# A change to a kernel

A Trainium2 kernel in raw Bass. Each change is traced through the code before it is run; then its result is given, and at the end why.

## The inputs

From the reference program:

~~~python
kernel_name = 'mk_cond_resid_d4_seqx_r4_e9dcd7'
~~~

The reference program's inputs, by name, type and shape:

~~~text
x: float32 [128, 64, 256]
itok_B_0_7: int32 [128]
condB_deltat: float32 [128]
itok_B_0_63: int32 [128]
L0_cond_weight: float32 [8, 256, 256]
L0_cond_bias: float32 [8, 256]
L1_cond_amplitudes: float32 [64]
L1_cond_frequencies: float32 [64]
L2_cond_W: float32 [64, 256, 256]
L2_cond_b: float32 [64, 256]
L3_cond_wi: float32 [1024, 256]
L3_cond_wo: float32 [256, 1024]
L3_cond_common_wi_a: float32 [16, 256]
L3_cond_common_wi_b: float32 [1024, 16]
L3_cond_common_wo_a: float32 [16, 1024]
L3_cond_common_wo_b: float32 [256, 16]
L3_cond_experts_wi_a: float32 [8, 16, 256]
L3_cond_experts_wi_b: float32 [8, 1024, 16]
L3_cond_experts_wo_a: float32 [8, 16, 1024]
L3_cond_experts_wo_b: float32 [8, 256, 16]
~~~

## The kernel

This version passes the check below. Parts that the changes do not touch are left out, as marked.

~~~python
from contextlib import ExitStack
import numpy as np
import concourse.bass as bass
from concourse import mybir
FP32 = mybir.dt.float32
F32R = mybir.dt.float32r
BF16 = mybir.dt.bfloat16
I32 = mybir.dt.int32
ALU = mybir.AluOpType
ACT = mybir.ActivationFunctionType
P = 128
BATCH, SEQ, D = 128, 64, 256
F = 1024
EXPERTS, RANK = 8, 16
CATEGORIES = 64
SPG = 4
GT = SPG * SEQ
GROUPS = BATCH // SPG
TILES = GT // P
HALVES = D // P
FT = F // P
PAIRS = FT // 2
PARTS = 3
PRODUCTS = [(2, 0), (0, 2), (1, 1), (1, 0), (0, 1), (0, 0)]
STACK_ROW = {(0, 2): 0, (1, 1): 16, (0, 1): 32, (2, 0): 48, (1, 0): 64, (0, 0): 80}
STACK_LOWS, STACK_MIDS, STACK_ROWS = 16, 48, 96
ALPHA = 2.0
REST_PLACES = 3
def spread_constants():
    spread = np.zeros((4 * RANK, STACK_ROWS), np.float32)
    for row in STACK_ROW.values():
        for r in range(RANK):
            spread[r::RANK, row + r] = 1.0
    return spread
def number_constants():
    return np.arange(P, dtype=np.float32).reshape(P, 1)
def cond_resid_kernel(nc, x, experts, delta_t, cats, w0, b0, amplitudes, frequencies, w2, b2, wi, wo,
                      common_wi_a, common_wi_b, common_wo_a, common_wo_b,
                      experts_wi_a, experts_wi_b, experts_wo_a, experts_wo_b,
                      identity, spread, numbers, out):
    x_rows = x.rearrange("b s d -> (b s) d").rearrange("(q t p) d -> q p t d", t=TILES, p=P)
    out_rows = out.rearrange("b s d -> (b s) d").rearrange("(q t p) d -> q p t d", t=TILES, p=P)
    parts_dram = nc.dram_tensor("parts_scratch", (PARTS, EXPERTS * RANK, F + D), BF16, kind="Internal").ap()
    rotation_dram = nc.dram_tensor("rotation_scratch", (2, BATCH * SEQ), FP32, kind="Internal").ap()
    ctx = ExitStack()
    with ctx:
        def sb(name, shape, dtype=FP32, stack=ctx):
            return stack.enter_context(nc.sbuf_tensor(name, shape, dtype))
        def sem(name):
            return ctx.enter_context(nc.semaphore(name))
        ident = sb("ident", [P, P])
        numbers_sb = sb("numbers_sb", [P, 1])
        wi_hi, wi_lo = (sb(f"wi_{n}", [P, HALVES, F], F32R) for n in ("hi", "lo"))
        wo_hi, wo_lo = (sb(f"wo_{n}", [P, FT, D], F32R) for n in ("hi", "lo"))
        factors = sb("factors", [P, EXPERTS, FT + HALVES, 2 * RANK], F32R)
        w0_parts = sb("w0_parts", [P, EXPERTS, PARTS, HALVES * D], BF16)
        lora_stack = sb("lora_stack", [P, EXPERTS, F + D], BF16)
        spread_sb = sb("spread_sb", [4 * RANK, STACK_ROWS], F32R)
        bias = sb("bias", [P, 2 * HALVES, BATCH])
        index_given = sb("index_given", [1, 2, BATCH], I32)
        index = sb("index", [1, 2, BATCH], I32)
        x_sb = sb("x_sb", [P, TILES, D])
        x_rest = sb("x_rest", [P, HALVES, GT])
        y2 = sb("y2", [P, 2, HALVES, GT])
        rotation = sb("rotation", [P, 2, GT])
        w2_raw = sb("w2_raw", [P, SPG, HALVES * D])
        factors_stage = sb("factors_stage", [P, SPG, FT + HALVES, 2 * RANK], F32R)
        y2_pair = sb("y2_pair", [P, HALVES, 2, GT], F32R)
        scratch = ExitStack()
        wi_nat = sb("wi_nat", [P, FT, D], FP32, scratch)
        w0_nat = sb("w0_nat", [P, EXPERTS, HALVES, D], FP32, scratch)
        ib_nat = sb("ib_nat", [P, FT, P], FP32, scratch)
        ob_nat = sb("ob_nat", [P, HALVES, P], FP32, scratch)
        cia = sb("cia", [RANK, D], FP32, scratch)
        cib_nat = sb("cib_nat", [P, FT, RANK], FP32, scratch)
        cob_nat = sb("cob_nat", [P, HALVES, RANK], FP32, scratch)
        cia2 = sb("cia2", [RANK, D], FP32, scratch)
        cib_t = sb("cib_t", [RANK, F], FP32, scratch)
        b0_nat = sb("b0_nat", [EXPERTS, D], FP32, scratch)
        b2_nat = sb("b2_nat", [CATEGORIES, D], FP32, scratch)
        index_all = sb("index_all", [CATEGORIES, 2, BATCH], I32, scratch)
        index_f = sb("index_f", [CATEGORIES, 2, BATCH], FP32, scratch)
        one_hot = sb("one_hot", [CATEGORIES, 2, BATCH], FP32, scratch)
        wo_nat = sb("wo_nat", [P, HALVES, F], FP32, scratch)
        ia_nat = sb("ia_nat", [P, D], FP32, scratch)
        oa_nat = sb("oa_nat", [P, F], FP32, scratch)
        coa2 = sb("coa2", [RANK, F], FP32, scratch)
        cob_t = sb("cob_t", [RANK, D], FP32, scratch)
        coa = sb("coa", [RANK, F], FP32, scratch)
        rest = sb("rest", [P, REST_PLACES, 512], FP32, scratch)
        rot = sb("rot", [P, 14, SEQ], FP32, scratch)
        dt_sb = sb("dt_sb", [P, 1], FP32, scratch)
        spread_in = sb("spread_in", [4 * RANK, STACK_ROWS], FP32, scratch)
        lora_parts = sb("lora_parts", [P, PARTS, F + D], BF16, scratch)
        scratch.close()
        w0_stage = sb("w0_stage", [P, SPG, PARTS, HALVES * D], BF16)
        w2_parts = sb("w2_parts", [P, SPG, PARTS, HALVES * D], BF16)
        x_parts = sb("x_parts", [P, PARTS, HALVES, GT], BF16)
        x_bias = sb("x_bias", [P, HALVES, GT])
        y0 = sb("y0", [P, HALVES, GT])
        y0_cos = sb("y0_cos", [P, HALVES, GT])
        y0_sin = sb("y0_sin", [P, HALVES, GT])
        y1 = sb("y1", [P, HALVES, GT])
        y1_rest = sb("y1_rest", [P, HALVES, GT])
        y1_parts = sb("y1_parts", [P, PARTS, HALVES, GT], BF16)
        y1_bias = sb("y1_bias", [P, HALVES, GT])
        low = sb("low", [2 * RANK, GT])
        low_pair = sb("low_pair", [4 * RANK, GT], F32R)
        stack_rest = sb("stack_rest", [P, GT])
        stack = sb("stack", [P, GT], BF16)
        y3 = sb("y3", [P, HALVES, GT])
        ib_stage = sb("ib_stage", [P, SPG, F], BF16)
        ob_stage = sb("ob_stage", [P, SPG, D], BF16)
        hid_pair = sb("hid_pair", [P, FT, 2, GT], F32R)
        out_sb = sb("out_sb", [P, TILES, D])
        banks = [ctx.enter_context(nc.psum_tensor(f"bank{n}", [P, 512], FP32)) for n in range(8)]
        def halves(bank):
            return bank[:, :].rearrange("p (h t) -> p h t", h=HALVES)
        turn_bank = banks[0]
        front_bank = banks[1]
        hidden_banks = banks[2:6]
        out_bank = banks[6]
        low_bank = banks[7]
        stack_bank = low_bank[0:STACK_ROWS, 0:GT]
        in_ident = sem("in_ident")
        in_index = sem("in_index")
        index_ready = sem("index_ready")
        in_rot = sem("in_rot")
        in_ia = sem("in_ia")
        in_oa = sem("in_oa")
        in_lora_b = sem("in_lora_b")
        in_common = sem("in_common")
        in_wi = [sem("in_wi0"), sem("in_wi1")]
        in_wo = sem("in_wo")
        in_bias = sem("in_bias")
        in_numbers = sem("in_numbers")
        in_spread = sem("in_spread")
        in_w0 = [sem(f"in_w0_{i}") for i in range(EXPERTS)]
        rot_step = sem("rot_step")
        rot_sines = sem("rot_sines")
        rot_angles = sem("rot_angles")
        rot_trig = sem("rot_trig")
        rot_saved = sem("rot_saved")
        spread_ready = sem("spread_ready")
        parts_saved = sem("parts_saved")
        in_stack = sem("in_stack")
        hot_cast = sem("hot_cast")
        hot_done = sem("hot_done")
        cia_scaled = sem("cia_scaled")
        coa_scaled = sem("coa_scaled")
        pre_full = sem("pre_full")
        pre_high = sem("pre_high")
        pre_rest = sem("pre_rest")
        pre_mid = sem("pre_mid")
        pre_low = sem("pre_low")
        x_in = sem("x_in")
        rotation_in = sem("rotation_in")
        w2_in = [sem(f"w2_in{s}") for s in range(SPG)]
        out_stored = sem("out_stored")
        x_turned = sem("x_turned")
        l0_full = sem("l0_full")
        l2_full = sem("l2_full")
        low1_full = sem("low1_full")
        low2_full = sem("low2_full")
        spread1_full = sem("spread1_full")
        spread2_full = sem("spread2_full")
        hidden_full = [sem(f"hidden_full{k}") for k in range(PAIRS)]
        out_full = sem("out_full")
        out_turned = sem("out_turned")
        x_high = sem("x_high")
        x_rested = sem("x_rested")
        x_biased = sem("x_biased")
        x_mid = sem("x_mid")
        x_split = sem("x_split")
        y0_done = sem("y0_done")
        y0_cos_done = sem("y0_cos_done")
        y0_sin_done = sem("y0_sin_done")
        y1_done = sem("y1_done")
        y1_high = sem("y1_high")
        y1_rested = sem("y1_rested")
        y1_mid = sem("y1_mid")
        y1_split = sem("y1_split")
        y1_biased = sem("y1_biased")
# ... lines 184 to 205 left out
        JOBS = []
        W0, WI, WO = ([(how, name, n) for n in range(count)] for how, name, count in
                      ((SPLIT3, "w0", EXPERTS), (SPLIT2, "wi", 4), (SPLIT2, "wo", FT // 2)))
        JOBS += [W0[0], (COPY, "cib", 0), W0[1], (COPY, "cib", 1), (COPY, "cob", 0)]
        JOBS += [WI[0], W0[2], WI[1], W0[3], WI[2], W0[4], WI[3], W0[5], (COPY, "bias", 0), W0[6], W0[7]]
        JOBS += [(SPLIT3, "ib", 0), (SPLIT3, "ib", 1), (SPLIT3, "ob", 0)]
        EARLY = len(JOBS)
        JOBS += [WO[0], WO[1], WO[2], WO[3], (SPLIT2, "oa", 0), (SPLIT2, "oa", 1), (SPLIT2, "ia", 0)]
        JOB_BANK = [j % 8 if j < 16 else 2 + (j - 16) % 6 for j in range(len(JOBS))]
        def job(name, n=0):
            return [i for i, (_, *which) in enumerate(JOBS) if which == [name, n]][0]
        THREES = [j for j in range(len(JOBS)) if JOBS[j][0] == SPLIT3]
        RESTS = [sum(JOBS[i][0] != COPY for i in range(j + 1)) for j in range(len(JOBS))]
        MID_LAG, LOW_LAG = 1, 2
        def job_views(j):
            how, name, n = JOBS[j]
            bank = banks[JOB_BANK[j]]
            if name == "w0":
# ... lines 224 to 248 left out
        SP, SCALAR, VECTOR = mybir.EngineType.SP, mybir.EngineType.Activation, mybir.EngineType.DVE
        def job_rest(j):
            columns = D if JOBS[j][1] == "ob" else 512
            return rest[:, THREES.index(j) % REST_PLACES, 0:columns]
        def group_indices(engine, which, q):
            _, values = nc.values_load_multi_w_load_instructions(
                index[0:1, which, bass.ds(SPG * q, SPG)], engines=(engine,), min_val=0,
                max_val=(EXPERTS, CATEGORIES)[which] - 1,
                skip_runtime_bounds_check_because="VectorE clamped the indices to this range")
            return values
        block = ctx.enter_context(nc.Block())
        @block.sync
        def _(sp):
            def load_w0(e):
                sp.dma_start(w0_nat[:, e], w0[e].rearrange("(h p) d -> p h d", p=P)).then_inc(in_w0[e], 16)
            def load_lora_b(nat, factors, t):
                sp.dma_start(nat[:, t, :].rearrange("p (e r) -> p e r", e=EXPERTS),
                             factors[:, P * t:P * (t + 1), :].rearrange("e p r -> p e r")).then_inc(in_lora_b, 16)
            def load_wi(half):
                t = slice(4 * half, 4 * half + 4)
                sp.dma_start(wi_nat[:, t], wi.rearrange("(t p) d -> p t d", p=P)[:, t]).then_inc(in_wi[half], 16)
# ... lines 270 to 299 left out
            def load_w2(q, s, category):
                sp.dma_start(w2_raw[:, s, :].rearrange("p (h d) -> p h d", h=HALVES),
                             w2[bass.ds(category, 1)].rearrange("o (h p) d -> p (o h) d", p=P)
                             ).then_inc(w2_in[s], 16)
            def load_rotation(q):
                sp.dma_start(rotation[:], rotation_dram[:, bass.ds(GT * q, GT)].partition_broadcast(P)
                             ).then_inc(rotation_in, 16)
            def load_x(q):
                sp.wait_ge(x_turned, q)
                sp.dma_start(x_sb[:], x_rows[bass.ds(q, 1)].rearrange("o p t d -> p (o t) d")).then_inc(x_in, 16)
            sp.wait_ge(index_ready, 1)
            categories = group_indices(SP, 1, 0)
            for s in range(SPG):
                load_w2(0, s, categories[s])
# ... lines 314 to 319 left out
            sp.wait_ge(pre_high, job("ob") + 1)
            sp.wait_ge(pre_mid, len(THREES))
            sp.wait_ge(pre_low, len(THREES))
            sp.dma_start(parts_dram.rearrange("q p c -> p q c"), lora_parts[:]).then_inc(parts_saved, 16)
            sp.wait_ge(parts_saved, 16)
# ... lines 325 to 327 left out
            def load_categories(q):
                categories = group_indices(SP, 1, q)
                for s in range(SPG):
                    sp.wait_ge(w2_split[s], q)
                    load_w2(q, s, categories[s])
            def load_factors(q):
                sp.wait_ge(y0_sin_done, q)
                load_rotation(q)
            def store(g):
                sp.wait_ge(out_taken, g + 2)
                sp.dma_start(out_rows[bass.ds(g, 1)].rearrange("o p t d -> p (o t) d"), out_sb[:]
                             ).then_inc(out_stored, 16)
# ... lines 340 to 353 left out
        def _(pool):
            steps = [0]
            def then(instruction):
                steps[0] += 1
                instruction.then_inc(rot_step, 1)
                pool.wait_ge(rot_step, steps[0])
            TWO_PI = 2.0 * np.pi
            ROUND = 1.5 * 2.0 ** 23
# ... lines 362 to 364 left out
            LIMIT = 3.1415925
# ... lines 366 to 391 left out
            def w2_take_high(q):
                for s in range(SPG):
                    pool.wait_ge(w2_high[s], q + 1)
                    nc.gpsimd.tensor_tensor(w2_raw[:, s, :], w2_raw[:, s, :], w2_parts[:, s, 0, :],
                                            ALU.subtract).then_inc(w2_rested[s], 1)
            def w2_take_mid(q):
                for s in range(SPG):
                    pool.wait_ge(w2_mid[s], q + 1)
                    nc.gpsimd.tensor_tensor(w2_parts[:, s, 2, :], w2_raw[:, s, :], w2_parts[:, s, 1, :],
                                            ALU.subtract).then_inc(w2_split[s], 1)
            def add_bias2(q):
                pool.wait_ge(y1_done, q + 1)
                b = bias[:, HALVES:2 * HALVES, bass.ds(SPG * q, SPG)].unsqueeze(3)
                nc.gpsimd.tensor_tensor(y1_bias[:].rearrange("p h (s t) -> p h s t", s=SPG),
                                        y1[:].rearrange("p h (s t) -> p h s t", s=SPG),
                                        b.to_broadcast([P, HALVES, SPG, SEQ]), ALU.add).then_inc(y1_biased, 1)
# ... lines 408 to 418 left out
        def _(act):
# ... lines 420 to 422 left out
            act.dma_start(coa[:], common_wo_a).then_inc(in_common, 16)
            def take_jobs(first, last):
                for j in range(first, last):
                    how, name, n = JOBS[j]
                    if (name, n) == ("wi", 0):
                        act.wait_ge(in_common, 64)
                        nc.scalar.mul(cia2[:], cia[:], ALPHA).then_inc(cia_scaled, 1)
                    bank, parts = job_views(j)
                    act.wait_ge(pre_full, j + 1)
                    nc.scalar.copy(parts[0], bank).then_inc(pre_high, 1)
                    if (name, n) == ("w0", 6):
                        act.wait_ge(rot_angles, 1)
                        nc.scalar.activation(rot[:, 10, :], rot[:, 8, :], ACT.Sin)
                        nc.scalar.activation(rot[:, 11, :], rot[:, 9, :], ACT.Sin).then_inc(rot_sines, 1)
                    for i in THREES:
                        if i + MID_LAG == j < EARLY or j == EARLY - 1 < i + MID_LAG:
                            act.wait_ge(pre_rest, RESTS[i])
                            nc.scalar.copy(job_views(i)[1][1], job_rest(i)).then_inc(pre_mid, 1)
            take_jobs(0, EARLY)
            def x_take_high(q):
                act.wait_ge(x_turned, q + 1)
                nc.scalar.copy(x_parts[:, 0], halves(turn_bank)).then_inc(x_high, 1)
            def x_take_mid(q):
                act.wait_ge(x_rested, q + 1)
                nc.scalar.copy(x_parts[:, 1], x_rest[:]).then_inc(x_mid, 1)
            def y1_take_high(q):
                act.wait_ge(y1_done, q + 1)
                nc.scalar.copy(y1_parts[:, 0], y1[:]).then_inc(y1_high, 1)
            def y1_take_mid(q):
                act.wait_ge(y1_rested, q + 1)
                nc.scalar.copy(y1_parts[:, 1], y1_rest[:]).then_inc(y1_mid, 1)
            def y2_take_high(q):
                act.wait_ge(y2_done, q + 1)
                nc.scalar.copy(y2_pair[:, :, 0], y2[:, bass.ds(q % 2, 1)].rearrange("p o h t -> p (o h) t")
                               ).then_inc(y2_high, 1)
            def low_take_high(q, summed, high):
                act.wait_ge(summed, q + 1)
                nc.scalar.copy(low_pair[0:2 * RANK], low[:]).then_inc(high, 1)
            def stack_take_high(q, full, high):
                act.wait_ge(full, q + 1)
                nc.scalar.copy(stack[0:STACK_ROWS], stack_bank).then_inc(high, 1)
            def stack_take_mid(q, rested, mid):
                act.wait_ge(rested, q + 1)
                nc.scalar.copy(stack[0:STACK_MIDS], stack_rest[0:STACK_MIDS]).then_inc(mid, 1)
            def hidden_take_high(g, k):
                act.wait_ge(hidden_full[k], g + 1)
                nc.scalar.activation(hid_pair[:, 2 * k:2 * k + 2, 0, :], halves(hidden_banks[k]), ACT.Relu
                                     ).then_inc(hid_high[k], 1)
            def w2_take_high(q, samples=range(SPG)):
                for s in samples:
                    act.wait_ge(w2_in[s], 16 * q + 16)
                    nc.scalar.copy(w2_parts[:, s, 0, :], w2_raw[:, s, :]).then_inc(w2_high[s], 1)
            def w2_take_mid(q, samples=range(SPG)):
                for s in samples:
                    act.wait_ge(w2_rested[s], q + 1)
                    nc.scalar.copy(w2_parts[:, s, 1, :], w2_raw[:, s, :]).then_inc(w2_mid[s], 1)
            def take_out(g):
                act.wait_ge(out_turned, g + 1)
                act.wait_ge(out_stored, 16 * g + 16)
                nc.scalar.copy(out_sb[:], turn_bank[:, :].rearrange("p (t d) -> p t d", t=TILES)
                               ).then_inc(out_taken, 1)
            def stage_ib(experts_of, samples):
                for s in samples:
                    last = nc.scalar.copy(ib_stage[0:STACK_ROWS, s, :],
                                          lora_stack[0:STACK_ROWS, bass.ds(experts_of[s], 1), 0:F].rearrange("p o c -> p (o c)"))
                last.then_inc(ib_staged, len(samples))
            def body(g, middle, front):
                n, m = g + 1, g + 2
                if front:
                    x_take_high(m)
                hidden_take_high(g, 0)
                hidden_take_high(g, 1)
                if front:
                    x_take_mid(m)
                hidden_take_high(g, 2)
                hidden_take_high(g, 3)
                if middle:
                    experts_of = group_indices(SCALAR, 0, n)
                    stage_ib(experts_of, [0, 1])
                    y2_take_high(n)
                if front:
                    w2_take_high(n + 1, [0, 1])
                low_take_high(g, low2_summed, low2_high)
                if front:
                    w2_take_high(n + 1, [2, 3])
                stack_take_high(g, spread2_full, stack2_high)
                stack_take_mid(g, stack2_rested, stack2_mid)
                if front:
                    w2_take_mid(n + 1)
                if middle:
                    stage_ib(experts_of, [2, 3])
                if front:
                    y1_take_high(m)
                if middle:
                    low_take_high(n, low1_summed, low1_high)
                    stack_take_high(n, spread1_full, stack1_high)
                take_out(g)
                if middle:
                    stack_take_mid(n, stack1_rested, stack1_mid)
                if front:
                    y1_take_mid(m)
            act.wait_ge(pre_full, EARLY)
            act.wait_ge(index_ready, 1)
            act.sem_inc(out_taken, 1)
            act.sem_inc(out_stored, 16)
            x_take_high(0)
            w2_take_high(0, [0])
            x_take_mid(0)
            w2_take_high(0, [1, 2, 3])
            take_jobs(EARLY, EARLY + 4)
            w2_take_mid(0)
            x_take_high(1)
            y1_take_high(0)
            take_jobs(EARLY + 4, EARLY + 6)
            y1_take_mid(0)
            x_take_mid(1)
            take_jobs(EARLY + 6, len(JOBS))
            y2_take_high(0)
            w2_take_high(1)
            act.wait_ge(pre_full, len(JOBS))
            act.wait_ge(rot_saved, 32)
            act.wait_ge(parts_saved, 16)
            act.wait_ge(spread_ready, 1)
            act.wait_ge(in_stack, 16 * len(STACK_ROW))
            low_take_high(0, low1_summed, low1_high)
            w2_take_mid(1, [0, 1])
            stack_take_high(0, spread1_full, stack1_high)
            stack_take_mid(0, stack1_rested, stack1_mid)
            y1_take_high(1)
            w2_take_mid(1, [2, 3])
            y1_take_mid(1)
            with act.Fori(0, GROUPS - 2) as g:
                body(g, True, True)
            body(GROUPS - 2, True, False)
            body(GROUPS - 1, False, False)
        @block.vector
        def _(dve):
            def index_rows():
                dve.wait_ge(in_index, 32)
                nc.vector.tensor_scalar(index[:, 0, :], index_given[:, 0, :], 0, EXPERTS - 1, ALU.max, ALU.min)
                nc.vector.tensor_scalar(index[:, 1, :], index_given[:, 1, :], 0, CATEGORIES - 1, ALU.max, ALU.min
                                        ).then_inc(index_ready, 1)
                dve.wait_ge(in_bias, 64)
                dve.wait_ge(in_numbers, 16)
                nc.vector.tensor_copy(index_f[:], index_all[:]).then_inc(hot_cast, 1)
                dve.wait_ge(hot_cast, 1)
                nc.vector.tensor_scalar(one_hot[:], index_f[:], numbers_sb[0:CATEGORIES, 0:1], None, ALU.is_equal
                                        ).then_inc(hot_done, 1)
            def take_jobs(first, last):
                for j in range(first, last):
                    how, name, n = JOBS[j]
                    if (name, n) == ("wi", 3):
                        index_rows()
                    if how != COPY:
                        bank, parts = job_views(j)
                        dve.wait_ge(pre_high, j + 1)
                    if how == SPLIT2:
                        nc.vector.tensor_tensor(parts[1], bank, parts[0], ALU.subtract).then_inc(pre_rest, 1)
                    if how == SPLIT3:
                        order = THREES.index(j)
                        if order >= REST_PLACES:
                            dve.wait_ge(pre_low, order - REST_PLACES + 1)
                        nc.vector.tensor_tensor(job_rest(j), bank, parts[0], ALU.subtract).then_inc(pre_rest, 1)
                    for i in THREES:
                        if i + LOW_LAG == j < EARLY or j == EARLY - 1 < i + LOW_LAG:
                            dve.wait_ge(pre_mid, THREES.index(i) + 1)
                            parts = job_views(i)[1]
                            nc.vector.tensor_tensor(parts[2], job_rest(i), parts[1], ALU.subtract).then_inc(pre_low, 1)
            take_jobs(0, EARLY)
            def stage_w0(experts_of, samples=range(SPG)):
                for s in samples:
                    last = nc.vector.tensor_copy(w0_stage[:, s].rearrange("p k c -> p (k c)"),
                                                 w0_parts[:, bass.ds(experts_of[s], 1)].rearrange("p o k c -> p (o k c)"))
                last.then_inc(w0_staged, len(samples))
            def stage_ob(experts_of):
                for s in range(SPG):
                    last = nc.vector.tensor_copy(ob_stage[0:STACK_ROWS, s, :],
                                                 lora_stack[0:STACK_ROWS, bass.ds(experts_of[s], 1), F:F + D].rearrange("p o c -> p (o c)"))
                last.then_inc(ob_staged, 1)
            def stage_ib(experts_of):
                for s in range(SPG):
                    last = nc.vector.tensor_copy(ib_stage[0:STACK_ROWS, s, :],
                                                 lora_stack[0:STACK_ROWS, bass.ds(experts_of[s], 1), 0:F].rearrange("p o c -> p (o c)"))
                last.then_inc(ib_staged, SPG)
            def stage_factors(experts_of):
                for s in range(SPG):
                    last = nc.vector.tensor_copy(factors_stage[:, s].rearrange("p k r -> p (k r)"),
                                                 factors[:, bass.ds(experts_of[s], 1)].rearrange("p o k r -> p (o k r)"))
                last.then_inc(factors_staged, 1)
            def x_take_rest(q):
                dve.wait_ge(x_high, q + 1)
                nc.vector.tensor_tensor(x_rest[:], halves(turn_bank), x_parts[:, 0], ALU.subtract).then_inc(x_rested, 1)
            def x_add_bias(q):
                b = bias[:, 0:HALVES, bass.ds(SPG * q, SPG)].unsqueeze(3)
                nc.vector.tensor_tensor(x_bias[:].rearrange("p h (s t) -> p h s t", s=SPG),
                                        turn_bank[:, :].rearrange("p (h s t) -> p h s t", h=HALVES, s=SPG),
                                        b.to_broadcast([P, HALVES, SPG, SEQ]), ALU.add).then_inc(x_biased, 1)
            def x_take_low(q):
                dve.wait_ge(x_mid, q + 1)
                nc.vector.tensor_tensor(x_parts[:, 2], x_rest[:], x_parts[:, 1], ALU.subtract).then_inc(x_split, 1)
            def hidden_take_low(g, k):
                dve.wait_ge(hid_high[k], g + 1)
                nc.vector.scalar_tensor_tensor(hid_pair[:, 2 * k:2 * k + 2, 1, :], halves(hidden_banks[k]), 0.0,
                                               hid_pair[:, 2 * k:2 * k + 2, 0, :], ALU.max, ALU.subtract
                                               ).then_inc(hid_split[k], 1)
            def l0_sum(q):
                dve.wait_ge(l0_full, q + 1)
                dve.wait_ge(x_biased, q + 1)
                nc.vector.tensor_tensor(y0[:], halves(front_bank), x_bias[:], ALU.add).then_inc(y0_done, 1)
            def rotate(q):
                dve.wait_ge(rotation_in, 16 * q + 16)
                dve.wait_ge(y0_done, q + 1)
                nc.vector.tensor_tensor(y0_cos[:], y0[:], rotation[:, 0, :].unsqueeze(1).to_broadcast([P, HALVES, GT]),
                                        ALU.mult).then_inc(y0_cos_done, 1)
                nc.vector.tensor_tensor(y0_sin[:], y0[:], rotation[:, 1, :].unsqueeze(1).to_broadcast([P, HALVES, GT]),
                                        ALU.mult).then_inc(y0_sin_done, 1)
            def rotate_sum(q):
                dve.wait_ge(y0_cos_done, q + 1)
                dve.wait_ge(y0_sin_done, q + 1)
                nc.vector.tensor_tensor(y1[:, 0], y0_cos[:, 0], y0_sin[:, 1], ALU.subtract)
                nc.vector.tensor_tensor(y1[:, 1], y0_sin[:, 0], y0_cos[:, 1], ALU.add).then_inc(y1_done, 1)
            def y1_take_rest(q):
                dve.wait_ge(y1_high, q + 1)
                nc.vector.tensor_tensor(y1_rest[:], y1[:], y1_parts[:, 0], ALU.subtract).then_inc(y1_rested, 1)
            def y1_take_low(q):
                dve.wait_ge(y1_mid, q + 1)
                nc.vector.tensor_tensor(y1_parts[:, 2], y1_rest[:], y1_parts[:, 1], ALU.subtract).then_inc(y1_split, 1)
            def low_sum(q, full, summed):
                dve.wait_ge(full, q + 1)
                products = low_bank[0:2 * RANK, :].rearrange("p (s a t) -> p s t a", s=SPG, a=2)
                nc.vector.tensor_reduce(low[:].rearrange("p (s t) -> p s t", s=SPG), products,
                                        mybir.AxisListType.X, ALU.add).then_inc(summed, 1)
            def low_take_low(q, high, split):
                dve.wait_ge(high, q + 1)
                nc.vector.tensor_tensor(low_pair[2 * RANK:4 * RANK], low[:], low_pair[0:2 * RANK], ALU.subtract
                                        ).then_inc(split, 1)
            def stack_take_rest(q, high, rested):
                dve.wait_ge(high, q + 1)
                nc.vector.tensor_tensor(stack_rest[0:STACK_MIDS], stack_bank[0:STACK_MIDS],
                                        stack[0:STACK_MIDS], ALU.subtract).then_inc(rested, 1)
            def stack_take_low(q, mid, done):
                dve.wait_ge(mid, q + 1)
                nc.vector.tensor_tensor(stack[0:STACK_LOWS], stack_rest[0:STACK_LOWS],
                                        stack[0:STACK_LOWS], ALU.subtract).then_inc(done, 1)
            def l2_sum(q):
                dve.wait_ge(l2_full, q + 1)
                dve.wait_ge(y1_biased, q + 1)
                nc.vector.tensor_tensor(y2[:, bass.ds(q % 2, 1)].rearrange("p o h t -> p (o h) t"),
                                        halves(front_bank), y1_bias[:], ALU.add).then_inc(y2_done, 1)
            def y2_take_low(q):
                dve.wait_ge(y2_high, q + 1)
                nc.vector.tensor_tensor(y2_pair[:, :, 1], y2[:, bass.ds(q % 2, 1)].rearrange("p o h t -> p (o h) t"),
                                        y2_pair[:, :, 0], ALU.subtract).then_inc(y2_split, 1)
            def l3_sum(g):
                dve.wait_ge(out_full, g + 1)
                nc.vector.tensor_tensor(y3[:], halves(out_bank),
                                        y2[:, bass.ds(g % 2, 1)].rearrange("p o h t -> p (o h) t"),
                                        ALU.add).then_inc(y3_done, 1)
            def body(g, middle, front):
                n, m = g + 1, g + 2
                if front:
                    next_experts_of = group_indices(VECTOR, 0, m)
                    stage_w0(next_experts_of, [0, 1])
                    x_take_rest(m)
                hidden_take_low(g, 0)
                hidden_take_low(g, 1)
                hidden_take_low(g, 2)
                hidden_take_low(g, 3)
                if front:
                    x_add_bias(m)
                    x_take_low(m)
                if middle:
                    experts_of = group_indices(VECTOR, 0, n)
                    l2_sum(n)
                if front:
                    stage_w0(next_experts_of, [2, 3])
                if middle:
                    y2_take_low(n)
                low_sum(g, low2_full, low2_summed)
                low_take_low(g, low2_high, low2_split)
                if middle:
                    stage_factors(experts_of)
                stack_take_rest(g, stack2_high, stack2_rested)
                stack_take_low(g, stack2_mid, stack2_done)
                if front:
                    l0_sum(m)
                    rotate(m)
                    rotate_sum(m)
                if middle:
                    low_sum(n, low1_full, low1_summed)
                l3_sum(g)
                if middle:
                    low_take_low(n, low1_high, low1_split)
                if front:
                    y1_take_rest(m)
                if middle:
                    stack_take_rest(n, stack1_high, stack1_rested)
                    stage_ob(experts_of)
                    stack_take_low(n, stack1_mid, stack1_done)
                if front:
                    y1_take_low(m)
            experts_of = group_indices(VECTOR, 0, 0)
            dve.wait_ge(pre_full, EARLY)
            x_take_rest(0)
            dve.wait_ge(pre_high, EARLY)
            dve.wait_ge(pre_mid, len(THREES))
            dve.wait_ge(pre_low, len(THREES))
            stage_w0(experts_of)
            x_take_low(0)
            x_add_bias(0)
            take_jobs(EARLY, EARLY + 4)
            l0_sum(0)
            rotate(0)
            rotate_sum(0)
            x_take_rest(1)
            y1_take_rest(0)
            take_jobs(EARLY + 4, EARLY + 6)
            y1_take_low(0)
            x_add_bias(1)
            x_take_low(1)
            take_jobs(EARLY + 6, len(JOBS))
            dve.wait_ge(pre_high, len(JOBS))
            dve.wait_ge(pre_rest, RESTS[-1])
            stage_factors(experts_of)
            stage_w0(group_indices(VECTOR, 0, 1))
            l2_sum(0)
            y2_take_low(0)
            dve.wait_ge(pre_full, len(JOBS))
            dve.wait_ge(rot_saved, 32)
            dve.wait_ge(parts_saved, 16)
            dve.wait_ge(spread_ready, 1)
            dve.wait_ge(in_stack, 16 * len(STACK_ROW))
            stage_ib(experts_of)
            l0_sum(1)
            low_sum(0, low1_full, low1_summed)
            low_take_low(0, low1_high, low1_split)
            rotate(1)
            rotate_sum(1)
            stack_take_rest(0, stack1_high, stack1_rested)
            stage_ob(experts_of)
            stack_take_low(0, stack1_mid, stack1_done)
            y1_take_rest(1)
            y1_take_low(1)
            with dve.Fori(0, GROUPS - 2) as g:
                body(g, True, True)
            body(GROUPS - 2, True, False)
            body(GROUPS - 1, False, False)
        @block.tensor
        def _(pe):
            pe.wait_ge(in_ident, 16)
            def free(j):
                before = [i for i in range(j) if JOB_BANK[i] == JOB_BANK[j]]
                if before:
                    pe.wait_ge(pre_high, before[-1] + 1)
                    pe.wait_ge(pre_rest, RESTS[before[-1]])
            def turn_x(q):
                pe.wait_ge(x_in, 16 * q + 16)
                for t in range(TILES):
                    for h in range(HALVES):
                        last = nc.tensor.transpose(halves(turn_bank)[:, h, P * t:P * (t + 1)],
                                                   x_sb[:, t, P * h:P * (h + 1)], ident[:])
                last.then_inc(x_turned, 1)
            arrived = {
                "ia": (in_ia, 16), "oa": (in_oa, 16), "ib": (in_lora_b, 16 * (FT + HALVES)), "cib": (in_common, 64),
                "wo": (in_wo, 16), "bias": (in_bias, 64),
            }
            def fill_banks(first, last):
                for j in range(first, last):
                    how, name, n = JOBS[j]
                    bank = banks[JOB_BANK[j]]
                    free(j)
                    if name in arrived and n == 0:
                        pe.wait_ge(*arrived[name])
                    if name == "w0":
                        pe.wait_ge(in_w0[n], 16)
                        for k in range(HALVES):
                            for h in range(HALVES):
                                last = nc.tensor.transpose(bank[:, D * k + P * h:D * k + P * (h + 1)],
                                                           w0_nat[:, n, h, P * k:P * (k + 1)], ident[:])
                    if name == "ia":
                        for h in range(HALVES):
                            last = nc.tensor.transpose(bank[:, P * h:P * (h + 1)], ia_nat[:, P * h:P * (h + 1)], ident[:])
                    if name == "oa":
                        for i in range(4):
                            t = 4 * n + i
                            last = nc.tensor.transpose(bank[:, P * i:P * (i + 1)], oa_nat[:, P * t:P * (t + 1)], ident[:])
                    if name == "ib":
                        for i in range(4):
                            last = nc.tensor.transpose(bank[:, P * i:P * (i + 1)], ib_nat[:, 4 * n + i, :], ident[:])
                    if name == "ob":
                        for h in range(HALVES):
                            last = nc.tensor.transpose(bank[:, P * h:P * (h + 1)], ob_nat[:, h, :], ident[:])
                    if name == "cib":
                        for i in range(4):
                            last = nc.tensor.transpose(bank[0:RANK, P * i:P * (i + 1)], cib_nat[:, 4 * n + i, :], ident[:])
                    if name == "cob":
                        for h in range(HALVES):
                            last = nc.tensor.transpose(bank[0:RANK, P * h:P * (h + 1)], cob_nat[:, h, :], ident[:])
                    if name == "bias":
                        pe.wait_ge(hot_done, 1)
# ... lines 823 to 849 left out
                    last.then_inc(pre_full, 1)
            fill_banks(0, EARLY - 1)
            last_there = max(i for i in range(EARLY) if JOB_BANK[i] == 0)
            pe.wait_ge(pre_high, last_there + 1)
            pe.wait_ge(pre_rest, RESTS[last_there])
            turn_x(0)
            fill_banks(EARLY - 1, EARLY)
            def per_sample(weights, parts, full):
                for h in range(HALVES):
                    for s in range(SPG):
                        count = 0
                        for w_part, a_part in PRODUCTS:
                            for k in range(HALVES):
                                c = D * k + P * h
                                last = nc.tensor.matmul(halves(front_bank)[:, h, SEQ * s:SEQ * (s + 1)],
                                                        weights[:, s, w_part, c:c + P],
                                                        parts[:, a_part, k, SEQ * s:SEQ * (s + 1)],
                                                        start=(count == 0), stop=(count == 2 * len(PRODUCTS) - 1))
                                count += 1
                last.then_inc(full, 1)
            def l0(q):
                pe.wait_ge(x_split, q + 1)
                pe.wait_ge(w0_staged, SPG * q + SPG)
                per_sample(w0_stage, x_parts, l0_full)
            def l2(q):
                pe.wait_ge(y1_split, q + 1)
                for s in range(SPG):
                    pe.wait_ge(w2_split[s], q + 1)
                per_sample(w2_parts, y1_parts, l2_full)
            def three(bank, w_hi, w_lo, a_hi, a_lo, start=False, stop=False):
                nc.tensor.matmul(bank, w_lo, a_hi, start=start, stop=False, skip_group_check=True)
                nc.tensor.matmul(bank, w_hi, a_lo, start=False, stop=False, skip_group_check=True)
                return nc.tensor.matmul(bank, w_hi, a_hi, start=False, stop=stop, skip_group_check=True)
            def low_products(q_tiles, first, pair):
                for s in range(SPG):
                    for k in range(q_tiles):
                        last = nc.tensor.matmul(low_bank[0:2 * RANK, 2 * SEQ * s:2 * SEQ * (s + 1)],
                                                factors_stage[:, s, first + k, :],
                                                pair[:, k, :, SEQ * s:SEQ * (s + 1)],
                                                start=(k == 0), stop=(k == q_tiles - 1))
                return last
            def low1(q):
                pe.wait_ge(y2_split, q + 1)
                pe.wait_ge(factors_staged, q + 1)
                low_products(HALVES, FT, y2_pair).then_inc(low1_full, 1)
            def low2(g):
                for k in range(PAIRS):
                    pe.wait_ge(hid_split[k], g + 1)
                low_products(FT, 0, hid_pair).then_inc(low2_full, 1)
            def spread_low(q, split, full):
                pe.wait_ge(split, q + 1)
                nc.tensor.matmul(stack_bank, spread_sb[:], low_pair[:], start=True, stop=True).then_inc(full, 1)
            def hidden_base(k):
                for i in range(2):
                    f = 2 * k + i
                    for h in range(HALVES):
                        three(halves(hidden_banks[k])[:, i, :], wi_hi[:, h, P * f:P * (f + 1)],
                              wi_lo[:, h, P * f:P * (f + 1)], y2_pair[:, h, 0, :], y2_pair[:, h, 1, :],
                              start=(i == 0 and h == 0), stop=(h == HALVES - 1))
            def hidden_lora(k):
                for i in range(2):
                    f = 2 * k + i
                    for s in range(SPG):
                        last = nc.tensor.matmul(halves(hidden_banks[k])[:, i, SEQ * s:SEQ * (s + 1)],
                                                ib_stage[0:STACK_ROWS, s, P * f:P * (f + 1)],
                                                stack[0:STACK_ROWS, SEQ * s:SEQ * (s + 1)],
                                                start=False, stop=True, skip_group_check=True)
                last.then_inc(hidden_full[k], 1)
            def out_half(h, waiting_for=None):
                for k in range(FT):
                    if waiting_for is not None and k % 2 == 0:
                        pe.wait_ge(hid_split[k // 2], waiting_for + 1)
                    three(halves(out_bank)[:, h, :], wo_hi[:, k, P * h:P * (h + 1)], wo_lo[:, k, P * h:P * (h + 1)],
                          hid_pair[:, k, 0, :], hid_pair[:, k, 1, :], start=(h == 0 and k == 0), stop=(k == FT - 1))
            def out_lora(g):
                pe.wait_ge(stack2_done, g + 1)
                pe.wait_ge(ob_staged, g + 1)
                for h in range(HALVES):
                    for s in range(SPG):
                        last = nc.tensor.matmul(halves(out_bank)[:, h, SEQ * s:SEQ * (s + 1)],
                                                ob_stage[0:STACK_ROWS, s, P * h:P * (h + 1)],
                                                stack[0:STACK_ROWS, SEQ * s:SEQ * (s + 1)],
                                                start=False, stop=True, skip_group_check=True)
                last.then_inc(out_full, 1)
            def turn_out(g, q):
                pe.wait_ge(y3_done, g + 1)
                pe.wait_ge(x_biased, q + 1)
                for t in range(TILES):
                    for h in range(HALVES):
                        last = nc.tensor.transpose(turn_bank[:, D * t + P * h:D * t + P * (h + 1)],
                                                   y3[:, h, P * t:P * (t + 1)], ident[:])
                last.then_inc(out_turned, 1)
            def body(g, middle, front):
                n, m = g + 1, g + 2
                hidden_base(2)
                if front:
                    pe.wait_ge(out_taken, g + 1)
                    turn_x(m)
                pe.wait_ge(stack1_done, g + 1)
                pe.wait_ge(ib_staged, SPG * g + SPG)
                hidden_lora(0)
                hidden_lora(1)
                hidden_base(3)
                hidden_lora(2)
                hidden_lora(3)
                if middle:
                    l2(n)
                if middle:
                    low2(g)
                    out_half(0)
                else:
                    out_half(0, waiting_for=g)
                    low2(g)
                    out_half(1)
                spread_low(g, low2_split, spread2_full)
                if front:
                    pe.wait_ge(y2_done, n + 1)
                    l0(m)
                if middle:
                    out_half(1)
                    pe.wait_ge(stack2_rested, g + 1)
                    low1(n)
                out_lora(g)
                if middle:
                    hidden_base(0)
                turn_out(g, m if front else GROUPS - 1)
                if middle:
                    spread_low(n, low1_split, spread1_full)
                    hidden_base(1)
            fill_banks(EARLY, EARLY + 4)
            l0(0)
            pe.wait_ge(x_biased, 1)
            turn_x(1)
            fill_banks(EARLY + 4, len(JOBS))
            l2(0)
            pe.wait_ge(y2_done, 1)
            l0(1)
            low1(0)
            hidden_base(0)
            pe.wait_ge(spread_ready, 1)
            spread_low(0, low1_split, spread1_full)
            hidden_base(1)
            with pe.Fori(0, GROUPS - 2) as g:
                body(g, True, True)
            body(GROUPS - 2, True, False)
            body(GROUPS - 1, False, False)
_INS = ['x', 'itok_B_0_7', 'condB_deltat', 'itok_B_0_63', 'L0_cond_weight', 'L0_cond_bias',
        'L1_cond_amplitudes', 'L1_cond_frequencies', 'L2_cond_W', 'L2_cond_b', 'L3_cond_wi', 'L3_cond_wo',
        'L3_cond_common_wi_a', 'L3_cond_common_wi_b', 'L3_cond_common_wo_a', 'L3_cond_common_wo_b',
        'L3_cond_experts_wi_a', 'L3_cond_experts_wi_b', 'L3_cond_experts_wo_a', 'L3_cond_experts_wo_b']
_OUT = ((BATCH, SEQ, D), 'float32')
def kernel(**inputs):
    import concourse.bacc as _bacc
    from concourse.bass_utils import run_bass_kernel_spmd as _run
    nc = _bacc.Bacc("TRN2", target_bir_lowering=False, num_devices=1)
    arrays, args = {}, []
    given = {name: np.ascontiguousarray(inputs[name]) for name in _INS}
    given["identity"] = np.eye(P, dtype=np.float32)
    given["spread"] = spread_constants()
    given["numbers"] = number_constants()
    for name, a in given.items():
        arrays[f"in_{name}_dram"] = a
        args.append(nc.dram_tensor(f"in_{name}_dram", a.shape, mybir.dt.from_np(a.dtype), kind="ExternalInput").ap())
    args.append(nc.dram_tensor("out_0_dram", _OUT[0], FP32, kind="ExternalOutput").ap())
    cond_resid_kernel(nc, *args)
    r = _run(nc, [arrays], core_ids=[0])
    return r.results[0]["out_0_dram"]
~~~

## The check

Each version is built for the chip and then run in the instruction-level simulator with its race detector on. The run must end, and the outputs must be finite and agree with the reference within bounds. A version can fail by a data race, a semaphore race, a deadlock, NaN or inf, wrong values, a read of memory that it has not written, or a refusal by the build. The simulator fills memory that was never written with NaN and refuses most reads of bytes that still belong to an earlier tile. The race detector takes semaphore waits and drains, with what follows from them, as order. Queue order serves between TensorE's matmuls and transposes, except in the row-tile case below; on another engine it does not order a compute instruction's write after an earlier compute instruction's read, whatever the distance. It also counts as data races, when nothing orders them, two engines on one PSUM bank and 32-partition quadrant, reads included; two matmuls from different row tiles of one tiling mode into one bank and quadrant; and two Pool instructions in which different Q7 cores both read or both write the same 16 partitions, the cores being counted from each operand's start partition. A wait on an engine's compute instruction covers its earlier compute instructions. Most reads of SBUF or PSUM bytes last written under another tensor's name are refused, padding included.

## Change 1, to the kernel above

~~~diff
--- before.py
+++ after.py
@@ -529,14 +529,14 @@
             w2_take_high(0, [0])
             x_take_mid(0)
             w2_take_high(0, [1, 2, 3])
-            take_jobs(EARLY, EARLY + 4)
+            take_jobs(EARLY, EARLY + 3)
             w2_take_mid(0)
             x_take_high(1)
+            take_jobs(EARLY + 3, EARLY + 4)
             y1_take_high(0)
-            take_jobs(EARLY + 4, EARLY + 6)
+            x_take_mid(1)
             y1_take_mid(0)
-            x_take_mid(1)
-            take_jobs(EARLY + 6, len(JOBS))
+            take_jobs(EARLY + 4, len(JOBS))
             y2_take_high(0)
             w2_take_high(1)
             act.wait_ge(pre_full, len(JOBS))
@@ -730,21 +730,20 @@
             stage_w0(experts_of)
             x_take_low(0)
             x_add_bias(0)
-            take_jobs(EARLY, EARLY + 4)
+            take_jobs(EARLY, EARLY + 3)
             l0_sum(0)
             rotate(0)
             rotate_sum(0)
             x_take_rest(1)
             y1_take_rest(0)
-            take_jobs(EARLY + 4, EARLY + 6)
+            x_add_bias(1)
             y1_take_low(0)
-            x_add_bias(1)
             x_take_low(1)
-            take_jobs(EARLY + 6, len(JOBS))
+            stage_w0(group_indices(VECTOR, 0, 1))
+            take_jobs(EARLY + 3, len(JOBS))
             dve.wait_ge(pre_high, len(JOBS))
             dve.wait_ge(pre_rest, RESTS[-1])
             stage_factors(experts_of)
-            stage_w0(group_indices(VECTOR, 0, 1))
             l2_sum(0)
             y2_take_low(0)
             dve.wait_ge(pre_full, len(JOBS))
@@ -976,11 +975,11 @@
                 if middle:
                     spread_low(n, low1_split, spread1_full)
                     hidden_base(1)
-            fill_banks(EARLY, EARLY + 4)
+            fill_banks(EARLY, EARLY + 3)
             l0(0)
             pe.wait_ge(x_biased, 1)
             turn_x(1)
-            fill_banks(EARLY + 4, len(JOBS))
+            fill_banks(EARLY + 3, len(JOBS))
             l2(0)
             pe.wait_ge(y2_done, 1)
             l0(1)
~~~

### Trace

1. Hunks in order.
   - ACT prologue: job 22 (EARLY + 3) moves after `x_take_high(1)`, `x_take_mid(1)` moves before `y1_take_mid(0)`, and jobs 23 to 25 become one last run. This touches turn_bank, x_parts, y1_parts, pre_high, x_high, x_mid, y1_high and y1_mid.
   - DVE prologue: job 22 moves after `x_take_low(1)`, `x_add_bias(1)` moves before `y1_take_low(0)`, and `stage_w0` for group 1 moves ahead of jobs 22 to 25. This touches w0_stage, x_bias, pre_rest and w0_staged.
   - PE prologue: `fill_banks(EARLY, EARLY + 3)` comes before `l0(0)`, and job 22 is filled after `turn_x(1)`. This touches bank 2, wo_nat, front_bank and turn_bank.

2. Job numbers. The list is 0 w0, 1 cib, 2 w0, 3 cib, 4 cob, 5 wi, 6 w0, 7 wi, 8 w0, 9 wi, 10 w0, 11 wi, 12 w0, 13 bias, 14 and 15 w0, 16 and 17 ib, 18 ob, so EARLY = 19. Then 19 to 22 are WO[0..3], 23 and 24 oa, 25 ia, and the length is 26. With `2 + (j - 16) % 6`, jobs 19 to 25 use banks 5, 6, 7, 2, 3, 4, 5. Job 22 is WO[3], in bank 2.

3. Does the new order deadlock?
   - PE fills 19 to 21, runs `l0(0)`, passes `pe.wait_ge(x_biased, 1)`, runs `turn_x(1)` and fills 22. `free(22)` asks for job 16 (pre_high 17 and its rest), long done. `free(25)` asks for job 19, done on DVE before `l0_sum(0)`. So PE's fills need nothing from the moved DVE job 22.
   - ACT: x_turned 2, then pre_full 23, then y1_done 1, then x_rested 2, then y1_rested 1.
   - DVE: l0_full 1, then x_high 2, then y1_high 1 (behind ACT's job 22), then y1_mid 1, x_mid 2, then pre_high 23.
   - Each wait is met by an instruction that is already reachable. No cycle.

4. Do the MID_LAG and LOW_LAG loops change? Their conditions need `j < EARLY` or `j == EARLY - 1`, so j = 22 adds nothing. The counts of pre_high, pre_rest and pre_full stay in job order on one engine each. Closed.

5. Is the earlier `stage_w0` for group 1 safe against `l0(0)` reading w0_stage? DVE passed `dve.wait_ge(l0_full, q + 1)` in `l0_sum(0)` before it, and that increment sits on the last matmul. Safe. `l0(1)` still waits for w0_staged 8 and x_split 2.

6. Is `x_add_bias(1)` safe? It overwrites x_bias, whose reader `l0_sum(0)` is on the same engine, and DVE later waited for y0_done 1 in `rotate(0)`. It reads turn_bank after x_high 2, which follows x_turned 2. ACT's read of that bank is finished by x_high, and PE next writes turn_bank only in the loop. Closed.

7. Bank 2 for job 22: PE writes it after job 16 was released; ACT reads after pre_full 23; DVE reads after pre_high 23. `l2(0)` and `l0(1)` write front_bank, not bank 2. `hidden_base(0)` writes bank 2 after `low1(0)`, behind y2_split and factors_staged, and `stage_factors` follows DVE's waits for all jobs. Closed.

8. Job 22 also reads wo_nat, a scratch tensor. `scratch.close()` releases those bytes, and later tensors are allocated over them. Which later tensor covers wo_nat, and who writes it when? Offsets from the start of wi_nat, per partition:
   - Scratch: wi_nat 0–8192, w0_nat –24576, ib_nat –28672, ob_nat –29696, cia –30720, cib_nat –31232, cob_nat –31360, cia2 –32384, cib_t –36480, b0_nat –37504, b2_nat –38528, index_all –39552, index_f –40576, one_hot –41600, wo_nat 41600–49792.
   - Afterwards: w0_stage 0–12288, w2_parts –24576, x_parts –27648, x_bias –29696, y0 –31744, y0_cos –33792, y0_sin –35840, y1 –37888, y1_rest –39936, y1_parts –43008, y1_bias 43008–45056, low –46080, and so on.
   - Every size here is a multiple of 128 bytes, so modest alignment does not move the picture.

9. wo_nat is `[P, HALVES, F]`: half 0 is 41600–45696, half 1 is 45696–49792. Four WO jobs fill 512 columns each, two F tiles by D, matching wo_hi `[P, FT, D]`. The wo branch of `fill_banks` is left out, but with the tiles in order, WO[3] takes columns 768 to 1023: half 0 bytes 44672–45696. These overlap y1_bias on 44672–45056.

10. y1_parts (39936–43008) meets only WO[0] and WO[1] columns of half 0. Those are jobs 19 and 20, still ahead of `l0(0)`. ACT's `y1_take_high(0)` additionally stands behind pre_full 23. So y1_parts is ordered.

11. Who writes y1_bias? Pool, in `add_bias2(0)`: `pool.wait_ge(y1_done, q + 1)`, then the tensor_tensor into `y1_bias`. Before the change, y1_done 1 follows DVE's wait for l0_full 1, and `l0(0)` stood behind all four WO fills on PE, so the reads of wo_nat were complete. The Trainium skill's tensor page says matmuls start and complete in program order, so that chain held. Afterwards WO[3] is issued after `l0(0)` and `turn_x(1)`; l0_full covers only jobs up to 21.

12. Can another wait order Pool behind job 22? The Pool prologue calls are left out. Among the printed waits, `w2_take_high(0)` and `w2_take_mid(0)` depend on ACT work placed before job 22. DVE reaches `rotate_sum(0)` having waited for l0_full and rotation_in, neither of which follows job 22. Pool cannot do group 1's `w2_take_high` first: ACT's `w2_take_high(1)` follows `y2_take_high(0)`, which needs `l2_sum(0)`, which needs y1_biased 1. Only a direct wait on pre_full or pre_high, not printed, would help. On the printed lines Pool's write of y1_bias and PE's read of wo_nat have no order.

13. Other aliases of wo_nat: low, low_pair, stack_rest, stack and y3 cover the rest, but are written after low1_full or later, and `low1(0)` is behind every fill on PE. oa_nat and ia_nat lie under y3, ib_stage and ob_stage, written after `pre_full` reaches 26 or later. These close.

14. Forecast. Deadlock, counts, banks and w0_stage close. The remaining fault is the overwritten scratch: Pool's `add_bias2(0)` may write y1_bias while, or before, PE transposes the last wo_nat columns. In time PE will probably read first, since its job 22 is only four transposes after `l0(0)`, so wrong values are less likely than a report by the race detector. The uncertainty is the unseen Pool prologue and the exact allocation.

Verdict before the run: it fails with a data race (chance of passing: 19 in 100).

### Result

The version failed with a data race.

~~~text
RaceCondition: Single-core race (core 0)
WRITE(y1_bias) without proper synchronization with prior op READ(wo_nat) which is PE instruction #200, but this WRITE is only synchronized with PE instructions through #194.
Prior Instruction I-1661 :  PE Matmult out=[dt.float32@bank2_set:[[512, 128], [1, 128]]] in=[dt.float32@ident_set:[[128, 128], [1, 128]], dt.float32@wo_nat_set+768:[[2048, 128], [1, 128]]] start_tensor_calc=False stop_tensor_calc=True tile_size=(128, 128) tile_position=(0, 0) 
Current Instruction I-360 :  PL TensorTensor wait:S[y1_done]>=1 out=[dt.float32@y1_bias_set:[[512, 128], [1, 512]]] in=[dt.float32@y1_set:[[512, 128], [1, 512]], dt.float32@bias_set+256:[[512, 128], [128, 2], [1, 4], [0, 64]]] op=AluOpType.add  update:S[y1_biased]++1
~~~

## Trying a fix

Steps 8 to 12 found this fault. The message's WRITE(y1_bias) is `add_bias2(0)` on Pool, whose wait y1_done>=1 covers PE only through #194; its READ(wo_nat) at +768 is job 22's, PE #200. Pool lacks a wait for pre_full 23.

~~~diff
--- before.py
+++ after.py
@@ -402,4 +402,5 @@
             def add_bias2(q):
                 pool.wait_ge(y1_done, q + 1)
+                pool.wait_ge(pre_full, job("wo", 3) + 1)
                 b = bias[:, HALVES:2 * HALVES, bass.ds(SPG * q, SPG)].unsqueeze(3)
                 nc.gpsimd.tensor_tensor(y1_bias[:].rearrange("p h (s t) -> p h s t", s=SPG),
~~~

`job("wo", 3) + 1` is 23, so Pool writes y1_bias only after PE's last read of wo_nat. PE reaches that increment through `l0(0)`, `turn_x(1)` and `free(22)`, none of which needs y1_biased, so no cycle appears. Later pre_full increments follow on the same engine, and in the loop the wait is already met. ACT's and DVE's path to y1 keeps its new order. The remaining risk is a second alias or a left-out Pool line; neither seems likely. Chance of passing: 90 in 100.

The patched version passed the check.

The run confirms that Pool's wait for pre_full 23 closes the reported race without a deadlock; the patched version was not run on a chip. It cures the fault. The move stays, but `add_bias2(0)` can no longer overlap `turn_x(1)` or WO[3]'s fill, and the wait is repeated, already met, for each later group. A DVE wait for pre_full 23 before `rotate_sum(0)` would also serve, but would hold y1 back.

## Why change 1 failed

The Trainium skill's overview page gives the rule: unsynchronised access to the same memory is a real hazard. A semaphore on one engine's compute instruction covers that engine's earlier compute instructions, and nothing issued after it.

Before change 1 all four WO fills stood ahead of `l0(0)` on PE, so l0_full, and y1_done behind it, carried their reads of wo_nat through to Pool.

On a chip, if PE were held back while Pool overwrites wo_nat, wo weights would be corrupted (not run).

The trace in hindsight. The forecast before the change's run was right. Steps 8, 9 and 11 decided it.

Step 13 is false in "oa_nat and ia_nat lie under y3, ib_stage and ob_stage": ia_nat is 49792–50816 and oa_nat 50816–54912, while ob_stage starts at 58880. Only y3 and ib_stage cover them; the ordering conclusion stands.

Step 12 rested on the left-out Pool prologue, and step 8 on the allocator's placement. The race report settles both: Pool had no wait that covered the read, and the two tensors do share bytes. Step 12 is too strict in "Only a direct wait on pre_full or pre_high, not printed, would help": a Pool wait for y1_high 1 would order the write too, since ACT's `y1_take_high(0)` stands behind pre_full 23. The patched version adds the direct wait on pre_full.

To carry over. When a read of a scratch tensor is moved past the instruction whose semaphore led later writers on, work out in bytes which tensors are overlaid on it and recheck what each one's first writer still waits for.
